# A change to a kernel

A Trainium2 kernel in raw Bass. Each change is traced through the code before it is run; then its result is given, and at the end why.

## The inputs

From the reference program:

~~~python
kernel_name = 'mk_seq_postln_d1_jaxref_r4_b56138'
_drawn_inputs = setup_inputs
def setup_inputs(seed: int=0):
    np.random.seed(seed)
    _w = jnp.asarray
    def _L0_attn_setup():
        import jax, jax.numpy as jnp
        import numpy as np
        import math
        D_MODEL = 512
        NUM_HEADS = 16
        HEAD_DIM = D_MODEL // NUM_HEADS
        key = jax.random.key(seed)
        k_x, k_wqkv, k_bqkv, k_wo, k_bo = jax.random.split(key, 5)
        B, S = (2, 512)
        scale = 1.0 / math.sqrt(D_MODEL)
        return {'x': jax.random.normal(k_x, (B, S, D_MODEL), dtype=jnp.float32), 'w_qkv': jax.random.normal(k_wqkv, (3 * D_MODEL, D_MODEL), dtype=jnp.float32) * scale, 'b_qkv': jax.random.normal(k_bqkv, (3 * D_MODEL,), dtype=jnp.float32) * 0.01, 'w_out': jax.random.normal(k_wo, (D_MODEL, D_MODEL), dtype=jnp.float32) * scale, 'b_out': jax.random.normal(k_bo, (D_MODEL,), dtype=jnp.float32) * 0.01}
    _L0_attn_in = _L0_attn_setup()
    def _L0_ffn_setup():
        import jax, jax.numpy as jnp
        import numpy as np
        ZERO_POINT = 128.0
        def _dequant(wq, scale):
            return (wq.astype(jnp.float32) - ZERO_POINT) * scale[:, None]
        key = jax.random.key(seed)
        ks = jax.random.split(key, 7)
        H, I = (512, 2048)
        B, S = (2, 512)
        hidden_state = jax.random.normal(ks[0], (B, S, H), dtype=jnp.float32)
        gate_w = jax.random.randint(ks[1], (I, H), 0, 64, dtype=jnp.int32)
        up_w = jax.random.randint(ks[2], (I, H), 0, 64, dtype=jnp.int32)
        down_w = jax.random.randint(ks[3], (H, I), 0, 64, dtype=jnp.int32)
        gate_scale = jax.random.uniform(ks[4], (I,), dtype=jnp.float32) * 0.02
        up_scale = jax.random.uniform(ks[5], (I,), dtype=jnp.float32) * 0.02
        down_scale = jax.random.uniform(ks[6], (H,), dtype=jnp.float32) * 0.02
        return {'hidden_state': hidden_state, 'gate_w': gate_w, 'gate_scale': gate_scale, 'up_w': up_w, 'up_scale': up_scale, 'down_w': down_w, 'down_scale': down_scale}
    _L0_ffn_in = _L0_ffn_setup()
    _d = {'L0_attn_x': _L0_attn_in['x'], 'L0_attn_w_qkv': _L0_attn_in['w_qkv'], 'L0_attn_b_qkv': _L0_attn_in['b_qkv'], 'L0_attn_w_out': _L0_attn_in['w_out'], 'L0_attn_b_out': _L0_attn_in['b_out'], 'L0_ffn_gate_w': _L0_ffn_in['gate_w'], 'L0_ffn_gate_scale': _L0_ffn_in['gate_scale'], 'L0_ffn_up_w': _L0_ffn_in['up_w'], 'L0_ffn_up_scale': _L0_ffn_in['up_scale'], 'L0_ffn_down_w': _L0_ffn_in['down_w'], 'L0_ffn_down_scale': _L0_ffn_in['down_scale']}
    _x0 = _d['L0_attn_x']
    _d['L0_attn_x'] = jax.random.normal(jax.random.fold_in(jax.random.key(seed), 1), (4, 512, 512), dtype=_x0.dtype)
    del _x0
    return _d
def setup_inputs(seed=0):
    import zlib
    import numpy as np
    out = dict(_drawn_inputs(seed))
    spreads = {}
    factors = {}
    for name, (base, spread) in spreads.items():
        noise = np.random.default_rng([zlib.crc32(name.encode()), seed]).standard_normal(out[name].shape)
        drawn = base * np.exp(spread * noise) if base else spread * noise
        out[name] = jnp.asarray(drawn.astype(out[name].dtype))
    for name, factor in factors.items():
        out[name] = (out[name] * factor).astype(out[name].dtype)
    return out
~~~

## The kernel

This version passes the check below. Parts that the changes do not touch are left out, as marked.

~~~python
import concourse.bass as bass
from concourse import mybir
from contextlib import ExitStack
from itertools import chain
def postln_block_kernel(nc: bass.Bass, x, w_qkv, b_qkv, w_out, b_out, gate_w, gate_scale, up_w, up_scale,
                        down_w, down_scale, out):
    F32, F32R, I32, U32 = mybir.dt.float32, mybir.dt.float32r, mybir.dt.int32, mybir.dt.uint32
    ALU, ACT = mybir.AluOpType, mybir.ActivationFunctionType
    P = 128
    B, S, D = x.shape
    HD = 32
    H = D // HD
    I = gate_w.shape[0]
    ND = D // P
    NT = S // P
    NI = I // P
    HG = P // HD
    NG = H // HG
    NE = 3 * D
    UNITS = NG * NT
    BLOCKS = NT * (NT + 1) // 2
    NORM_AT = 5
    STEPS = NT * HG
    PLACE_STEPS = [0, 2, 5, 7]
    X_STEPS = [8, 10, 12, 14]
    AHEAD = 2
    SCALE = float(HD) ** -0.5
    EPS = 1e-5
    ZERO_POINT = 128.0
    EXACT = 4096
    FLOOR = -3.0e38
    TPR = 4
    NROUND = (NE + D) // (P * TPR)
    STACK = 3 * HD
    STACK_DMAS = 6 * 16
    FRONT = ([("x", c) for c in range(ND)] + [("q", 0), ("k", 0)] + [("v", t) for t in range(NT)] +
             [("q", 1), ("k", 1)])
    def filling(first, ahead, g):
        jobs = [("q", g + 2), ("k", g + 2)] if ahead or g + 2 < NG else []
        if g == 0 and not first:
            return jobs + [("o", t) for t in range(NT)], [4, 5] * (STEPS // 2)
        if g == NG - 2 and ahead:
            return jobs + [("v", 0), ("v", 1)], [0, 0] + [3, 4] * 6 + [3, 3]
        if g == NG - 1 and ahead:
            return jobs + [("v", 2), ("v", 3)], [3] * STEPS
        if g == NG - 3:
            return jobs, [3] * 8 + [0] * 8
        return jobs, [2] * 12 + [0] * 4 if jobs else [0] * STEPS
    def filled(first, ahead):
        over = {}
        for g in range(NG):
            jobs, counts = filling(first, ahead, g)
            for n, job in enumerate(jobs):
                step = next(s for s in range(STEPS) if sum(counts[:s + 1]) >= 3 * ND * (n + 1))
                over.setdefault(g * STEPS + step + 1, []).append(job)
        return over
    def batch_jobs(first, ahead):
        jobs = []
        for g in range(NG):
            jobs += filling(first, ahead, g)[0]
            if g == NG - 3:
                jobs += [("x", c) for c in range(ND)]
            jobs += [("r", g)]
        return jobs if ahead else jobs + [("f", t) for t in range(NT)]
    IN_FIRST, PER_BATCH = len(batch_jobs(True, True)), len(batch_jobs(False, True))
    assert IN_FIRST % 2 == 0 and PER_BATCH % 2 == 0
    class Jobs:
        def __init__(self, batches, jobs, before):
            self.batches = batches
            self.place = {job: before + n for n, job in enumerate(jobs)}
        def bank(self, *job):
            return self.place[job] % 2
        def done(self, *job):
            return self.batches * (PER_BATCH // 2) + self.place[job] // 2 + 1
        def before_it(self, *job):
            return None if self.place[job] < 2 else self.done(*job) - 1
    front_jobs = Jobs(0, FRONT, 0)
    def jobs_of(b, first, ahead):
        if first:
            return Jobs(0, batch_jobs(True, ahead), len(FRONT))
        return Jobs(b - 1, batch_jobs(False, ahead), len(FRONT) + IN_FIRST)
    def jobs_before(b):
        return Jobs(b - 1, batch_jobs(False, True), len(FRONT) + IN_FIRST - PER_BATCH)
    y1_dram = nc.dram_tensor("y1_scratch", (B * S, D), F32, kind="Internal").ap()
    x_v = x.rearrange("b (t p) d -> b p t d", p=P)
    y1_v = y1_dram.rearrange("(b t p) d -> b p t d", p=P, t=NT)
    out_v = out.rearrange("b (t p) d -> b p t d", p=P)
    assert NI // TPR == B
    scan_v = [w.rearrange("(r t p) c -> r p t c", p=P, t=TPR) for w in (gate_w, up_w)] + [
        down_w.rearrange("(t p) (r c) -> r p t c", p=P, c=TPR * P)]
    gate_v = gate_w.rearrange("(i p) d -> i p d", p=P)
    up_v = up_w.rearrange("(i p) d -> i p d", p=P)
    down_v = down_w.rearrange("(t p) (r c) -> r t p c", p=P, c=TPR * P)
    FIRST_PIECES = [("g", 0), ("u", 0)] + [("d", 0, t) for t in range(ND)]
    def pieces_at(i):
        r, t = i // TPR + 1, i % TPR
        return ([("g", i + 1), ("u", i + 1)] if i + 1 < NI else []) + [("d", r, t) if r < NI // TPR else ("y", t)]
    PIECES = FIRST_PIECES + [p for i in range(NI) for p in pieces_at(i)]
    WEIGHTS = [p for p in PIECES if p[0] != "y"]
    INTS = 10
    HIDS = NT
    SHIFTS = 4
    TURNS = list(range(9)) + [("y", 0)] + list(range(9, 12)) + [("y", 2)] + list(range(12, NI))
    LAST = B - 1
    PER_SCAN = 2
    SCANS = len(scan_v) * PER_SCAN
    SCAN_STEPS = [2 * STEPS + 9, 2 * STEPS + 11, 3 * STEPS + 5, 3 * STEPS + 7]
    LATE_SCAN_STEPS = [2, 4]
    def of_batch(view, b):
        return view[bass.ds(b, 1)].rearrange("o p t d -> (o p) t d")
    ctx = ExitStack()
    with ctx:
        def sb(name, shape, dt=F32, where=ctx):
            return where.enter_context(nc.sbuf_tensor(name, shape, dt))
        def sem(name):
            return ctx.enter_context(nc.semaphore(name))
        def sem_pair(name):
            return [sem(f"{name}{i}") for i in range(2)]
        ident = sb("ident", [P, P])
        x_tok = sb("x_tok", [P, NT, D])
        xT_hi = sb("xT_hi", [P, ND, S], F32R)
        xT_lo = sb("xT_lo", [P, ND, S], F32R)
        z_tok = sb("z_tok", [P, NT, D])
        scan_rows = sb("scan_rows", [P, 1])
        scan_top = sb("scan_top", [1, 1])
        wide_flag = sb("wide_flag", [1, 1], I32)
        ln_stat = sb("ln_stat", [P, NT, 6])
        ln_mv = sb("ln_mv", [P, NT, 2])
        ln_var = sb("ln_var", [P, NT])
        ln_rstd = sb("ln_rstd", [P, NT])
        half_power = sb("half_power", [P, NT])
        att = ExitStack()
        q_stack = [sb(f"q_stack{i}", [STACK, HG, S], F32R, att) for i in range(2)]
        k_stack = [sb(f"k_stack{i}", [STACK, HG, S], F32R, att) for i in range(2)]
        wT_hi = sb("wT_hi", [P, ND, NE + D], F32R, att)
        wT_lo = sb("wT_lo", [P, ND, NE + D], F32R, att)
        q_hi = sb("q_hi", [P, S], F32R, att)
        q_lo = sb("q_lo", [P, S], F32R, att)
        k_hi = sb("k_hi", [P, S], F32R, att)
        k_lo = sb("k_lo", [P, S], F32R, att)
        v_tok = sb("v_tok", [P, NT, D], F32, att)
        v_next = sb("v_next", [P, NT, D], F32, att)
        attT_hi = sb("attT_hi", [P, NG, S], F32R, att)
        attT_lo = sb("attT_lo", [P, NG, S], F32R, att)
        causal = sb("causal", [P, S], F32, att)
        row_max = sb("row_max", [P, NT, HG], F32, att)
        neg_max = sb("neg_max", [P, NT, HG], F32, att)
        row_sum = sb("row_sum", [P, NT, HG], F32, att)
        inv_sum = sb("inv_sum", [P, 2, NT, HG], F32, att)
        inv_wide = sb("inv_wide", [P, NT + 1, HG, HD], F32, att)
        invT = sb("invT", [P, S], F32, att)
        attT = sb("attT", [P, S], F32, att)
# ... lines 153 to 158 left out
        P_WIDTH = [(qb + 1) * P for qb in range(NT)]
        P_FIRST = [HG * sum(P_WIDTH[:qb]) for qb in range(NT)]
# ... lines 161 to 191 left out
        bank = [ctx.enter_context(nc.psum_tensor(f"bank{i}", [P, 512], F32)) for i in range(8)]
# ... lines 193 to 263 left out
        def wait_alone(eng, sem, value):
            value = eng.to_reg(value) if not isinstance(value, int) else value
            eng.wait_ge(consts_ready, 1)
            eng.wait_ge(sem, value)
        def turns_of(ahead):
            return TURNS if ahead else list(range(NI))
        def piece_place(piece, weights):
            gateT, upT, downT = weights
            kind, n = piece[:2]
            if kind == "g":
                return gateT[:, :, n * P:(n + 1) * P]
            if kind == "u":
                return upT[:, :, n * P:(n + 1) * P]
            if kind == "d":
                return downT[:, TPR * n:TPR * (n + 1), piece[2] * P:(piece[2] + 1) * P]
            return yT_next[:, n, :].rearrange("p (t q) -> p t q", t=NT)
        def piece_evicted(piece):
            if piece[0] == "y":
                return yT_kept, piece[1] + 1
            return fw_placed, WEIGHTS.index(piece) + 1
        def evict_block(eng, parity, b, n, copy):
            eng.wait_ge(pT_full, b * (NG * BLOCKS) + n + 1)
            copy(probsT[:, n % 2, :, :], pT[parity][:, :].rearrange("p (j q) -> p j q", j=HG)).then_inc(
                pT_evicted[parity], 1)
        def wide_place(g, qb):
            return qb if qb else NT * (g % 2)
        def block_of(u, kb):
            g, qb = divmod(u, NT)
            return g * BLOCKS + qb * (qb + 1) // 2 + kb
        def by_row(wT, first):
            return wT[:, :, bass.ds(first, P)].rearrange("p c (d j) -> p c j d", j=HG)
# ... lines 295 to 297 left out
            def load_w(r):
                src = w_qkv[r * TPR * P:(r + 1) * TPR * P, :] if r < NE // (TPR * P) else w_out
                sp.dma_start(w_stage[r], src.rearrange("(s p) d -> p s d", p=P)).then_inc(w_loaded[r], 16)
# ... lines 301 to 314 left out
            def stack(jobs, b, r):
                wait_alone(sp, pj_drained[jobs.bank("k", r)], jobs.done("k", r))
                if r >= 2:
                    wait_alone(sp, score_full, b * (UNITS * HG) + (r - 1) * (NT * HG))
                for n, (qs, ks) in enumerate(((q_hi, k_hi), (q_hi, k_lo), (q_lo, k_hi))):
                    to = slice(HD * n, HD * (n + 1))
                    sp.dma_start(q_stack[r % 2][to, :, :].bitcast(F32), qs[:, :].bitcast(F32)).then_inc(stacked, 16)
                    sp.dma_start(k_stack[r % 2][to, :, :].bitcast(F32), ks[:, :].bitcast(F32)).then_inc(stacked, 16)
            stack(front_jobs, 0, 0)
            stack(front_jobs, 0, 1)
            def store_y1(b):
                for t in range(NT):
                    wait_alone(sp, y1_done, b * NT + t + 1)
                    sp.dma_start(of_batch(y1_v, b)[:, t, :], z_tok[:, t, :]).then_inc(y1_stored, 16)
            def load_scan(b, k):
                if k > 0:
                    wait_alone(sp, scanned, b * SCANS + k * PER_SCAN)
                sp.dma_start(x_tok[:, :, :].bitcast(I32), of_batch(scan_v[k], b)).then_inc(scan_loaded, 16)
# ... lines 333 to 360 left out
            def load_piece(m):
                kind, n = WEIGHTS[m][:2]
                if m >= INTS:
                    sp.wait_ge(fw_shifted, m - INTS + 1)
                src = gate_v[n] if kind == "g" else up_v[n] if kind == "u" else down_v[n, WEIGHTS[m][2]]
                sp.dma_start(w_int[:, m % INTS, :], src).then_inc(fw_loaded[m % INTS], 16)
# ... lines 367 to 380 left out
            def store_out(b):
                for t in range(NT):
                    wait_alone(sp, out_done, b * NT + t + 1)
                    sp.dma_start(of_batch(out_v, b)[:, t, :], z_tok[:, t, :]).then_inc(out_stored, 16)
            def ffn_batch(b, ahead):
                if ahead:
                    wait_alone(sp, yT_kept, b * ND)
                    sp.dma_start(x_tok[:, :, :], of_batch(y1_v, b + 1)).then_inc(y_loaded, 16)
                store_out(b - 1)
                wait_alone(sp, out_stored, b * (16 * NT))
                sp.dma_start(z_tok[:, :, :], of_batch(y1_v, b)).then_inc(r_loaded, 16)
# ... lines 392 to 408 left out
            def root(b, var, rstd):
                pool.wait_ge(var, b + 1)
                nc.gpsimd.tensor_tensor(ln_rstd[:, :], ln_var[:, :], half_power[:, :], ALU.pow).then_inc(rstd, 1)
            def apply_norm(b, t):
                if t == 0:
                    root(b, var_done, rstd_done)
                    wait_alone(pool, rstd_done, b + 1)
                nc.gpsimd.tensor_scalar(z_tok[:, t, :], z_tok[:, t, :], ln_mv[:, t, 0:1], ln_rstd[:, t:t + 1],
                                        ALU.subtract, ALU.mult).then_inc(y1_done, 1)
            def att_lo(b, g):
                pool.wait_ge(att_hi_done, b * NG + g + 1)
                nc.gpsimd.tensor_tensor(attT_lo[:, g, :], attT[:, :], attT_hi[:, g, :].bitcast(F32),
                                        ALU.subtract).then_inc(att_ready, 1)
            def batch(b, first):
                for u in range(UNITS):
                    g, qb = divmod(u, NT)
                    wait_alone(pool, inv_done, b * UNITS + u + 1)
                    nc.gpsimd.tensor_copy(inv_wide[:, wide_place(g, qb), :, :],
                                          inv_sum[:, g % 2, qb, :].unsqueeze(2).broadcast_to((P, HG, HD))).then_inc(inv_widened, 1)
                    if g > 0 and qb == 0:
                        att_lo(b, g - 1)
                    if NORM_AT <= u < NORM_AT + NT and not first:
                        apply_norm(b - 1, u - NORM_AT)
                    if u == UNITS - 2:
                        pool.wait_ge(z_loaded, b * 16 + 16)
                        for t in range(NT):
                            last = nc.gpsimd.tensor_tensor(z_tok[:, t, :], z_tok[:, t, :], bias_o[:, :], ALU.add)
                        last.then_inc(res_ready, 1)
                att_lo(b, NG - 1)
            batch(0, True)
            with pool.Fori(1, B) as b:
                batch(b, False)
            pool.wait_ge(scan_rows_done, 1)
            nc.gpsimd.tensor_reduce(scan_top[:, :], scan_rows[:, :], mybir.AxisListType.XYZWC, ALU.max).then_inc(scan_top_done, 1)
            pool.wait_ge(scan_top_done, 1)
            nc.gpsimd.tensor_scalar(wide_flag[:, :], scan_top[:, :], 0.0, None, ALU.is_gt).then_inc(scan_done, 1)
            for t in range(NT):
                apply_norm(B - 1, t)
            with pool.Fori(0, B - 1) as b:
                root(b, var2_done, rstd2_done)
            for t in range(NT):
                pool.wait_ge(var2_done, B + t)
                nc.gpsimd.tensor_tensor(ln_rstd[:, t:t + 1], ln_var[:, t:t + 1], half_power[:, t:t + 1],
                                        ALU.pow).then_inc(rstd2_done, 1)
        @block.scalar
        def _(act):
            act.wait_ge(consts_ready, 1)
            nc.scalar.activation(ln_rstd[:, :], half_power[:, :], ACT.Exp).then_inc(pT_evicted[0], 1)
            with act.Fori(0, NROUND // 2) as r:
                for s in range(TPR):
                    act.wait_ge(w_full, r * TPR + s + 1)
                    nc.scalar.activation(by_row(wT_hi, r * (TPR * P) + s * P),
                                         w_bank[s][:, :].rearrange("p (c j d) -> p c j d", c=ND, j=HG),
                                         ACT.Copy).then_inc(w_hi_done, 1)
            act.wait_ge(bias_loaded, 16 * (HG + 2))
            def x_hi(jobs, c):
                act.wait_ge(pj_full[jobs.bank("x", c)], jobs.done("x", c))
                nc.scalar.activation(xT_hi[:, c, :], pj[jobs.bank("x", c)][:, :], ACT.Copy).then_inc(x_hi_done, 1)
            def qk_hi(jobs, b, kind, r):
                n = "qk".index(kind)
                act.wait_ge(pj_full[jobs.bank(kind, r)], jobs.done(kind, r))
                if r >= 1:
                    act.wait_ge(stacked, (b * NG + r) * STACK_DMAS)
                chunk = n * NG + r % NG
                nc.scalar.activation((q_hi, k_hi)[n][:, :], pj[jobs.bank(kind, r)][:, :], ACT.Identity,
                                     bias=bias_qk[:, chunk:chunk + 1]).then_inc(qk_hi_done, 1)
            def exponentials(b, u, j):
                act.wait_ge(neg_done, b * UNITS + u + 1)
                qb = u % NT
                nc.scalar.activation(probs[qb][:, j, :], probs[qb][:, j, :], ACT.Exp, bias=neg_max[:, qb, j:j + 1],
                                     scale=SCALE, accum_out=row_sum[:, qb, j:j + 1]).then_inc(exp_done, 1)
            def place_values(b, first, t):
                if not first:
                    act.wait_ge(pv_full, b * NG)
                jobs = front_jobs if first else jobs_before(b)
                act.wait_ge(pj_drained[jobs.bank("v", t)], jobs.done("v", t))
                nc.scalar.activation(v_tok[:, t, :], v_next[:, t, :], ACT.Copy).then_inc(v_placed, 1)
            def keep_inverse(jobs, b, g):
                act.wait_ge(pj_full[jobs.bank("r", g)], jobs.done("r", g))
                nc.scalar.activation(invT[:, :], pj[jobs.bank("r", g)][:, :], ACT.Copy).then_inc(inv_kept, 1)
            def att_hi(jobs, b, g):
                act.wait_ge(pj_drained[jobs.bank("r", g)], jobs.done("r", g))
                nc.scalar.activation(attT_hi[:, g, :], attT[:, :], ACT.Copy).then_inc(att_hi_done, 1)
            for c in range(ND):
                x_hi(front_jobs, c)
            for r in range(2):
                if r == 1:
                    with act.Fori(NROUND // 2, NROUND) as r2:
                        for s in range(TPR):
                            act.wait_ge(w_full, r2 * TPR + s + 1)
                            nc.scalar.activation(wT_hi[:, :, bass.ds(r2 * (TPR * P) + s * P, P)],
                                                 w_bank[s][:, :].rearrange("p (c e) -> p c e", c=ND),
                                                 ACT.Copy).then_inc(w_hi_done, 1)
                for kind in "qk":
                    qk_hi(front_jobs, 0, kind, r)
                    if r == 1 and kind == "q":
                        for j in range(HG):
                            exponentials(0, 0, j)
            def scan(b, n):
                act.wait_ge(scan_loaded, (b * len(scan_v) + n // PER_SCAN + 1) * 16)
                if n or not (isinstance(b, int) and b == 0):
                    act.wait_ge(scanned, b * SCANS + n)
                w = NT // PER_SCAN
                t = n % PER_SCAN * w
                nc.scalar.activation(scan_excess[:, :], x_tok[:, t:t + w, :].rearrange("p t d -> p (t d)").bitcast(U32),
                                     ACT.Relu, bias=minus_exact[:, 0:1],
                                     accum_out=scan_sums[:, bass.ds(b * SCANS + n, 1)]).then_inc(scanned, 1)
            def batch(b, first, ahead):
                jobs, over = jobs_of(b, first, ahead), filled(first, ahead)
                for u in range(UNITS):
                    g, qb = divmod(u, NT)
                    for j in range(HG):
                        s = qb * HG + j
                        for kind, n in over.get(u * HG + j, []):
                            if kind in "qk":
                                qk_hi(jobs, b, kind, n)
                        if j <= qb and block_of(u, j) % 2 == 0:
                            evict_block(act, 0, b, block_of(u, j),
                                        lambda o, i: nc.scalar.activation(o, i, ACT.Copy))
                        if j < HG // 2 and (ahead or u + 1 < UNITS):
                            exponentials(b, u + 1, 2 * j)
                            exponentials(b, u + 1, 2 * j + 1)
                        if u * HG + j == 1 and not first:
                            att_hi(jobs_before(b), b - 1, NG - 1)
                        if u * HG + j in PLACE_STEPS[0 if first else 1:]:
                            place_values(b, first, PLACE_STEPS.index(u * HG + j))
                        if g > 0 and s == 0:
                            keep_inverse(jobs, b, g - 1)
                        if g > 0 and s == 2:
                            att_hi(jobs, b, g - 1)
                        if g == NG - 3 and s in X_STEPS:
                            x_hi(jobs, X_STEPS.index(s))
                        if u * HG + j in LATE_SCAN_STEPS and not first:
                            scan(b - 1, len(SCAN_STEPS) + LATE_SCAN_STEPS.index(u * HG + j))
                        if u * HG + j in SCAN_STEPS:
                            scan(b, SCAN_STEPS.index(u * HG + j))
                keep_inverse(jobs, b, NG - 1)
                if ahead:
                    place_values(b + 1, False, 0)
                else:
                    att_hi(jobs, b, NG - 1)
                for n in range(len(SCAN_STEPS), 0 if ahead else SCANS):
                    scan(b, n)
            batch(0, True, True)
            with act.Fori(1, B - 1) as b:
                batch(b, False, True)
            batch(B - 1, False, False)
            def evict_piece(n, weights):
                act.wait_ge(piece_full, n + 1)
                nc.scalar.activation(piece_place(PIECES[n], weights),
                                     piece_bank[n % 2][:, :].rearrange("p (c e) -> p c e", c=TPR),
                                     ACT.Copy).then_inc(piece_evicted(PIECES[n])[0], 1)
            def gate_out(b, i, bank):
                act.wait_ge(gate_full, b * NI + i + 1)
                nc.scalar.activation(silu[:, i % 2, :], bank[:, :], ACT.Silu,
                                     scale=g_scale[:, i:i + 1]).then_inc(silu_done, 1)
            def hidden_hi(b, i):
                act.wait_ge(hid_done, b * NI + i + 1)
                nc.scalar.activation(hid_hi[:, i % HIDS, :], hid[:, i % 2, :], ACT.Copy).then_inc(hid_hi_done, 1)
            def y_hi(b):
                act.wait_ge(up_full, (b + 1) * NI)
                for c in range(ND):
                    act.wait_ge(yT_kept, b * ND + c + 1)
                    nc.scalar.activation(xT_hi[:, c, :], yT_next[:, c, :], ACT.Copy).then_inc(yT_hi_done, 1)
            def first_batch(weights):
                for n in range(len(FIRST_PIECES)):
                    evict_piece(n, weights)
                act.wait_ge(scales_loaded, 48)
                n = len(FIRST_PIECES)
                for i in range(NI):
                    gate_out(0, i, gate_acc[0])
                    evict_piece(n, weights)
                    hidden_hi(0, i)
                    for m in range(1, len(pieces_at(i))):
                        evict_piece(n + m, weights)
                    n += len(pieces_at(i))
            act.wait_ge(scan_done, 1)
            wide = act.value_load(wide_flag[0:1, 0:1], min_val=0, max_val=1)
            with act.If(wide < 1):
                first_batch(exact_weights)
            with act.If(wide > 0):
                first_batch(wide_weights)
            y_hi(0)
            def ffn_batch(b, ahead):
                turns = turns_of(ahead)
                for n, i in enumerate(turns):
                    if isinstance(i, tuple):
                        for c in (i[1], i[1] + 1):
                            act.wait_ge(yT_full, (b - 1) * ND + c + 1)
                            nc.scalar.activation(yT_next[:, c, :], (gate_acc, up_acc)[c % 2][n % 2][:, :],
                                                 ACT.Copy).then_inc(yT_kept, 1)
                    else:
                        gate_out(b, i, gate_acc[n % 2])
                        hidden_hi(b, i)
                if ahead:
                    y_hi(b)
            with act.Fori(1, B - 1) as b:
                ffn_batch(b, True)
            ffn_batch(B - 1, False)
        @block.vector
        def _(dve):
            nc.vector.memset(ln_stat[:, :, :], 0.0).then_inc(pT_evicted[1], 1)
            nc.vector.memset(ln_mv[:, :, :], 0.0).then_inc(d_done, 1)
            with dve.Fori(0, NROUND // 2) as r:
                for s in range(TPR):
                    first = r * (TPR * P) + s * P
                    dve.wait_ge(w_hi_done, r * TPR + s + 1)
                    nc.vector.tensor_tensor(by_row(wT_lo, first),
                                            w_bank[s][:, :].rearrange("p (c j d) -> p c j d", c=ND, j=HG),
                                            by_row(wT_hi, first).bitcast(F32), ALU.subtract).then_inc(w_free, 1)
            dve.wait_ge(bias_loaded, 16 * (HG + 2))
            dve.wait_ge(consts_ready, 1)
            def x_lo(jobs, count, c):
                dve.wait_ge(x_hi_done, count + c + 1)
                nc.vector.tensor_tensor(xT_lo[:, c, :], pj[jobs.bank("x", c)][:, :], xT_hi[:, c, :].bitcast(F32),
                                        ALU.subtract).then_inc(pj_drained[jobs.bank("x", c)], 1)
            def qk_lo(jobs, b, kind, r):
                n = "qk".index(kind)
                chunk = n * NG + r % NG
                dve.wait_ge(qk_hi_done, (b * NG + r) * 2 + n + 1)
                nc.vector.scalar_tensor_tensor(
                    out=(q_lo, k_lo)[n][:, :], in0=pj[jobs.bank(kind, r)][:, :], scalar=bias_qk[:, chunk:chunk + 1],
                    in1=(q_hi, k_hi)[n][:, :].bitcast(F32), op0=ALU.add,
                    op1=ALU.subtract).then_inc(pj_drained[jobs.bank(kind, r)], 1)
            def values(jobs, t):
                dve.wait_ge(pj_full[jobs.bank("v", t)], jobs.done("v", t))
                nc.vector.tensor_tensor(v_next[:, t, :], pj[jobs.bank("v", t)][:, :], bias_v[:, :],
                                        ALU.add).then_inc(pj_drained[jobs.bank("v", t)], 1)
            def tile_max(b, u, j):
                qb = u % NT
                w = P_WIDTH[qb]
                wait_alone(dve, score_full, (b * UNITS + u) * HG + j + 1)
                nc.vector.tensor_tensor_reduce(
                    out=probs[qb][:, j, :], in0=score[j % 2][:, 0:w], in1=causal[:, S - w:S], scale=1.0, scalar=FLOOR,
                    op0=ALU.add, op1=ALU.max, accum_out=row_max[:, qb, j:j + 1]).then_inc(max_done, 1)
            def negate_max(b, u):
                qb = u % NT
                dve.wait_ge(max_done, (b * UNITS + u + 1) * HG)
                nc.vector.tensor_scalar(neg_max[:, qb, :], row_max[:, qb, :], -SCALE, None, ALU.mult).then_inc(neg_done, 1)
            def inverse_sum(b, u):
                qb = u % NT
                dve.wait_ge(exp_done, (b * UNITS + u + 1) * HG)
                nc.vector.reciprocal(inv_sum[:, u // NT % 2, qb, :], row_sum[:, qb, :]).then_inc(inv_done, 1)
            def normalise(jobs, b, g):
                dve.wait_ge(inv_kept, b * NG + g + 1)
                dve.wait_ge(pv_full, b * NG + g + 1)
                nc.vector.tensor_tensor(attT[:, :], pv_acc[g % 2][:, :], invT[:, :], ALU.mult).then_inc(pj_drained[jobs.bank("r", g)], 1)
            def statistics(b, t, stat, mv):
                nc.vector.bn_stats(ln_stat[:, t, :], z_tok[:, t, :]).then_inc(stat, 1)
                wait_alone(dve, stat, b * NT + t + 1)
                nc.vector.bn_aggr(ln_mv[:, t, :], ln_stat[:, t, :]).then_inc(mv, 1)
            def variance(b, mv, var):
                dve.wait_ge(mv, (b + 1) * NT)
                nc.vector.tensor_scalar(ln_var[:, :], ln_mv[:, :, 1], EPS, None, ALU.add).then_inc(var, 1)
            def apply_norm(b, t, rstd, done):
                dve.wait_ge(rstd, b + 1)
                nc.vector.tensor_scalar(z_tok[:, t, :], z_tok[:, t, :], ln_mv[:, t, 0:1], ln_rstd[:, t:t + 1],
                                        ALU.subtract, ALU.mult).then_inc(done, 1)
# ... lines 667 to 684 left out
            def outputs(jobs, kind, b, t):
                dve.wait_ge(pj_full[jobs.bank(kind, t)], jobs.done(kind, t))
                if t == 0:
                    dve.wait_ge(res_ready, b + 1)
                nc.vector.tensor_tensor(z_tok[:, t, :], pj[jobs.bank(kind, t)][:, :], z_tok[:, t, :],
                                        ALU.add).then_inc(pj_drained[jobs.bank(kind, t)], 1)
            def output_statistics(jobs, kind, b, t):
                dve.wait_ge(pj_drained[jobs.bank(kind, t)], jobs.done(kind, t))
                statistics(b, t, stat_done, mv_done)
            def shift_piece(m):
                dve.wait_ge(fw_loaded[m % INTS], 16 * (m // INTS + 1))
                if m >= SHIFTS:
                    dve.wait_ge(piece_full, PIECES.index(WEIGHTS[m - SHIFTS]) + 1)
                nc.vector.tensor_scalar(w_shift[:, m % SHIFTS, :], w_int[:, m % INTS, :], -ZERO_POINT, None,
                                        ALU.add).then_inc(fw_shifted, 1)
            def take(jobs, b, over):
                for kind, n in over:
                    if kind == "v":
                        values(jobs, n)
                    if kind == "o":
                        outputs(jobs, kind, b - 1, n)
            def batch(b, first, ahead):
                jobs, over = jobs_of(b, first, ahead), filled(first, ahead)
                for u in range(UNITS):
                    g, qb = divmod(u, NT)
                    for j in range(HG):
                        s = qb * HG + j
                        take(jobs, b, over.get(u * HG + j, []))
                        if ahead or u + AHEAD < UNITS:
                            tile_max(b, u + AHEAD, j)
                        if j <= qb and block_of(u, j) % 2 == 1:
                            evict_block(dve, 1, b, block_of(u, j), nc.vector.tensor_copy)
                        if j == 2 and (ahead or u + 1 < UNITS):
                            inverse_sum(b, u + 1)
                        if g > 0 and s == 1:
                            normalise(jobs, b, g - 1)
                        for kind, n in over.get(u * HG + j, []):
                            if kind in "qk":
                                qk_lo(jobs, b, kind, n)
                            if kind == "o":
                                output_statistics(jobs, kind, b - 1, n)
                        if g == NG - 3 and s - 1 in X_STEPS:
                            x_lo(jobs, (b + 1) * ND, X_STEPS.index(s - 1))
                    if ahead or u + AHEAD < UNITS:
                        negate_max(b, u + AHEAD)
# ... lines 730 to 745 left out
            def hidden(b, i, bank):
                dve.wait_ge(up_full, b * NI + i + 1)
                dve.wait_ge(silu_done, b * NI + i + 1)
                nc.vector.scalar_tensor_tensor(out=hid[:, i % 2, :], in0=bank[:, :], scalar=u_scale[:, i:i + 1],
                                               in1=silu[:, i % 2, :], op0=ALU.mult, op1=ALU.mult).then_inc(hid_done, 1)
                dve.wait_ge(hid_hi_done, b * NI + i + 1)
                nc.vector.tensor_tensor(hid_lo[:, i % HIDS, :], hid[:, i % 2, :], hid_hi[:, i % HIDS, :].bitcast(F32),
                                        ALU.subtract).then_inc(hid_ready, 1)
            def y_lo(b):
                for c in range(ND):
                    dve.wait_ge(yT_hi_done, b * ND + c + 1)
                    nc.vector.tensor_tensor(xT_lo[:, c, :], yT_next[:, c, :], xT_hi[:, c, :].bitcast(F32),
                                            ALU.subtract).then_inc(yT_done, 1)
            def drain_down(b, t):
                dve.wait_ge(down_full, (b + 1) * NI - (NT - 1 - t if isinstance(b, int) and b == LAST else 0))
                nc.vector.tensor_tensor(d_scaled[:, t, :], down_acc[t][:, :], d_scale[:, :], ALU.mult).then_inc(d_done, 1)
            def add_residual(b, t):
                dve.wait_ge(d_done, b * NT + t + 2)
                nc.vector.tensor_tensor(z_tok[:, t, :], d_scaled[:, t, :], z_tok[:, t, :], ALU.add).then_inc(z2_done, 1)
                dve.wait_ge(z2_done, b * NT + t + 1)
                statistics(b, t, stat2_done, mv2_done)
            def finish(b):
                dve.wait_ge(r_loaded, b * 16 + 16)
                for t in range(NT):
                    add_residual(b, t)
                    yield
                variance(b, mv2_done, var2_done)
                yield
                for t in range(NT):
                    apply_norm(b, t, rstd2_done, out_done)
                    yield
# ... lines 777 to 790 left out
            def ffn_batch(b, ahead):
                steps = finish(b - 1)
                for n, i in enumerate(turns_of(ahead)):
                    if not isinstance(i, tuple):
                        hidden(b, i, up_acc[n % 2])
                        next(steps, None)
                if ahead:
                    y_lo(b)
                    for t in range(NT):
                        drain_down(b, t)
# ... lines 801 to 813 left out
        def _(pe):
            pe.wait_ge(consts_ready, 1)
            def transpose_weights(r):
                for s in range(TPR):
                    pe.wait_ge(w_loaded[r] if r else w_first[s], 16)
                    if r >= 1:
                        pe.wait_ge(w_free, (r - 1) * TPR + s + 1)
                    for c in range(ND):
                        last = nc.tensor.transpose(w_bank[s][:, c * P:(c + 1) * P], w_stage[r][:, s, c * P:(c + 1) * P],
                                                   ident[:, :])
                    last.then_inc(w_full, 1)
            def bank_for(jobs, *job):
                if jobs.before_it(*job) is not None:
                    pe.wait_ge(pj_drained[jobs.bank(*job)], jobs.before_it(*job))
                return pj[jobs.bank(*job)]
            def transpose_x(jobs, b, c):
                if c == 0:
                    pe.wait_ge(x_loaded, b * 16 + 16)
                acc = bank_for(jobs, "x", c)
                for t in range(NT):
                    last = nc.tensor.transpose(acc[:, t * P:(t + 1) * P], x_tok[:, t, c * P:(c + 1) * P], ident[:, :])
                last.then_inc(pj_full[jobs.bank("x", c)], 1)
# ... lines 836 to 847 left out
                        last = nc.tensor.matmul(acc[:, :], wT_lo[:, c, e], xT_hi[:, c, :], start=False, stop=final)
                        if final:
                            last.then_inc(pj_full[jobs.bank(kind, r)], 1)
                        yield
            def project_values(jobs, t):
                acc = bank_for(jobs, "v", t)
                tok = slice(t * P, (t + 1) * P)
                for c in range(ND):
                    for n, (a, w) in enumerate(((xT_hi, wT_hi), (xT_hi, wT_lo), (xT_lo, wT_hi))):
                        last = nc.tensor.matmul(acc[:, :], a[:, c, tok], w[:, c, 2 * D:3 * D], start=c == 0 and n == 0,
                                                stop=c == ND - 1 and n == 2)
                        if c == ND - 1 and n == 2:
                            last.then_inc(pj_full[jobs.bank("v", t)], 1)
                        yield
            def scores(b, u, j):
                r, qb = divmod(u, NT)
                n = (b * UNITS + u) * HG + j
                w = P_WIDTH[qb]
                if qb == 0 and j == 0:
                    pe.wait_ge(stacked, (b * NG + r + 1) * STACK_DMAS)
                if u > 0 or j >= 2:
                    pe.wait_ge(max_done, n - 1)
                nc.tensor.matmul(score[j % 2][:, 0:w], q_stack[r % 2][:, j, qb * P:(qb + 1) * P],
                                 k_stack[r % 2][:, j, 0:w], start=True, stop=True).then_inc(score_full, 1)
            def transpose_block(b, u, kb):
                n = block_of(u, kb)
                qb = u % NT
                pe.wait_ge(pT_evicted[n % 2], b * (NG * BLOCKS // 2) + n // 2 + 1)
                for j in range(HG):
                    if kb == 0:
                        pe.wait_ge(exp_done, (b * UNITS + u) * HG + j + 1)
                    last = nc.tensor.transpose(pT[n % 2][:, j * P:(j + 1) * P], probs[qb][:, j, kb * P:(kb + 1) * P],
                                               ident[:, :])
                last.then_inc(pT_full, 1)
            def weighted_values(jobs, first, b, u, kb):
                n = block_of(u, kb)
                g, qb = divmod(u, NT)
                if qb == 0 and not (first and g < 2):
                    old, r = (jobs, g - 2) if g >= 2 else (jobs_before(b), g - 2 + NG)
                    pe.wait_ge(pj_drained[old.bank("r", r)], old.done("r", r))
                if g == 0 and kb == qb:
                    pe.wait_ge(v_placed, b * NT + kb + 1)
                pe.wait_ge(pT_evicted[n % 2], b * (NG * BLOCKS // 2) + n // 2 + 2)
                for j in range(HG):
                    h = g * HG + j
                    last = nc.tensor.matmul(pv_acc[g % 2][j * HD:(j + 1) * HD, qb * P:(qb + 1) * P],
                                            v_tok[:, kb, h * HD:(h + 1) * HD], probsT[:, n % 2, j, :],
                                            start=kb == 0, stop=kb == qb)
                if qb == NT - 1 and kb == qb:
                    last.then_inc(pv_full, 1)
            def transpose_inverse(jobs, b, g):
                acc = bank_for(jobs, "r", g)
                pe.wait_ge(inv_widened, b * UNITS + (g + 1) * NT)
                for qb in range(NT):
                    last = nc.tensor.transpose(acc[:, qb * P:(qb + 1) * P],
                                               inv_wide[:, wide_place(g, qb), :, :].rearrange("p j d -> p (j d)"), ident[:, :])
                last.then_inc(pj_full[jobs.bank("r", g)], 1)
            for r in range(NROUND // 2):
                transpose_weights(r)
            for c in range(ND):
                transpose_x(front_jobs, 0, c)
            pe.wait_ge(w_free, NROUND // 2 * TPR)
            for _ in project(front_jobs, front_jobs, 0):
                pass
            for r in range(NROUND // 2, NROUND):
                transpose_weights(r)
            pe.wait_ge(w_free, NROUND * TPR)
            for t in range(NT):
                for _ in project_values(front_jobs, t):
                    pass
            work = project(front_jobs, None, 1)
            for u in range(AHEAD):
                for j in range(HG):
                    scores(0, u, j)
                    for _ in range(3):
                        next(work)
            next(work, None)
            def project_out(jobs, kind, b, t):
                acc = bank_for(jobs, kind, t)
                tok = slice(t * P, (t + 1) * P)
                for c in range(NG):
                    if t == 0:
                        pe.wait_ge(att_ready, b * NG + c + 1)
                    for n, (a, w) in enumerate(((attT_hi, wT_hi), (attT_hi, wT_lo), (attT_lo, wT_hi))):
                        last = nc.tensor.matmul(acc[:, :], a[:, c, tok], w[:, c, NE:NE + D], start=c == 0 and n == 0,
                                                stop=c == NG - 1 and n == 2)
                        if c == NG - 1 and n == 2:
                            last.then_inc(pj_full[jobs.bank(kind, t)], 1)
                        yield
            def batch(b, first, ahead):
                jobs = jobs_of(b, first, ahead)
                waiting = None
                for u in range(UNITS):
                    g, qb = divmod(u, NT)
                    if qb == 0:
                        spread, counts = filling(first, ahead, g)
                        work = chain(project(jobs, jobs if g + 2 == NG else None, g + 2) if spread else [],
                                     *(project_out(jobs, "o", b - 1, t) for kind, t in spread if kind == "o"),
                                     *(project_values(jobs, t) for kind, t in spread if kind == "v"))
                    for j in range(HG):
                        s = qb * HG + j
                        if ahead or u + AHEAD < UNITS:
                            scores(b, u + AHEAD, j)
                        if j <= qb:
                            transpose_block(b, u, j)
                        if waiting:
                            weighted_values(jobs, first, b, *waiting)
                        waiting = (u, j) if j <= qb else None
                        for _ in range(counts[s]):
                            next(work)
                        if g == NG - 3 and s in X_STEPS:
                            transpose_x(jobs, b + 1, X_STEPS.index(s))
                    if qb == NT - 1:
                        transpose_inverse(jobs, b, g)
                weighted_values(jobs, first, b, *waiting)
                if not ahead:
                    for t in range(NT):
                        for _ in project_out(jobs, "f", b, t):
                            pass
            batch(0, True, True)
            with pe.Fori(1, B - 1) as b:
                batch(b, False, True)
            batch(B - 1, False, False)
            def ffn(w_gate, w_up, w_down, form):
                last_jobs = jobs_of(B - 1, False, False)
                def transpose_y(b, c, acc):
                    if c == 0:
                        pe.wait_ge(y_loaded, b * 16)
                    for t in range(NT):
                        last = nc.tensor.transpose(acc[:, t * P:(t + 1) * P], x_tok[:, t, c * P:(c + 1) * P], ident[:, :])
                    return last
                def transpose_piece(n):
                    piece = PIECES[n]
                    if n >= 2:
                        pe.wait_ge(*piece_evicted(PIECES[n - 2]))
                    acc = piece_bank[n % 2]
                    if piece[0] == "y":
                        transpose_y(1, piece[1], acc).then_inc(piece_full, 1)
                        return
                    m = WEIGHTS.index(piece)
                    pe.wait_ge(fw_shifted, m + 1)
                    for c in range(TPR):
                        last = nc.tensor.transpose(acc[:, c * P:(c + 1) * P], w_shift[:, m % SHIFTS, c * P:(c + 1) * P],
                                                   ident[:, :])
                    last.then_inc(piece_full, 1)
                def gate_up(b, i, n, arrived):
                    cols = slice(i * P, (i + 1) * P)
                    for kind, w, acc, full in (("g", w_gate, gate_acc, gate_full), ("u", w_up, up_acc, up_full)):
                        if isinstance(b, int) and b == 0:
                            pe.wait_ge(*piece_evicted((kind, i)))
                        for c in range(ND):
                            if i == 0 and kind == "g":
                                arrived(c)
                            nc.tensor.matmul(acc[n][:, :], w[:, c, cols], form(xT_hi[:, c, :]), start=c == 0, stop=False)
                            last = nc.tensor.matmul(acc[n][:, :], w[:, c, cols], form(xT_lo[:, c, :]), start=False, stop=c == ND - 1)
                        last.then_inc(full, 1)
                def down_block(b, i, t):
                    tok = slice(t * P, (t + 1) * P)
                    nc.tensor.matmul(down_acc[t][:, :], form(hid_hi[:, i % HIDS, tok]), w_down[:, i, :], start=i == 0, stop=False)
                    return nc.tensor.matmul(down_acc[t][:, :], form(hid_lo[:, i % HIDS, tok]), w_down[:, i, :], start=False,
                                            stop=i == NI - 1)
                def down(b, i):
                    pe.wait_ge(hid_ready, b * NI + i + 1)
                    if i == 0:
                        pe.wait_ge(d_done, b * NT + 1)
                    for t in range(NT):
                        last = down_block(b, i, t)
                    last.then_inc(down_full, 1)
                for t in range(NT - 2, NT):
                    pe.wait_ge(pj_drained[last_jobs.bank("f", t)], last_jobs.done("f", t))
                n = 0
                for piece in FIRST_PIECES:
                    transpose_piece(n)
                    n += 1
                for i in range(NI):
                    if i >= 1:
                        pe.wait_ge(hid_done, i)
                    gate_up(0, i, 0, lambda c: pe.wait_ge(pj_drained[last_jobs.bank("x", c)], last_jobs.done("x", c)))
                    for piece in pieces_at(i)[:-1]:
                        transpose_piece(n)
                        n += 1
                    if i >= 1:
                        if (i - 1) % TPR == 0:
                            pe.wait_ge(*piece_evicted(("d", (i - 1) // TPR, ND - 1)))
                        down(0, i - 1)
                    transpose_piece(n)
                    n += 1
                down(0, NI - 1)
                pe.wait_ge(yT_kept, ND)
                def ffn_batch(b, ahead):
                    turns = turns_of(ahead)
                    for n, i in enumerate(turns):
                        if n >= 2:
                            before = turns[n - 2]
                            if isinstance(before, tuple):
                                pe.wait_ge(yT_kept, b * ND + before[1] + 2)
                            else:
                                pe.wait_ge(hid_done, b * NI + before + 1)
                        if isinstance(i, tuple):
                            for c in (i[1], i[1] + 1):
                                transpose_y(b + 1, c, (gate_acc, up_acc)[c % 2][n % 2]).then_inc(yT_full, 1)
                            continue
                        gate_up(b, i, n % 2, lambda c: pe.wait_ge(yT_done, (b - 1) * ND + c + 1))
                        if i >= 1 and (ahead or i - 1 < NI - NT):
                            down(b, i - 1)
                    if ahead:
                        down(b, NI - 1)
                with pe.Fori(1, B - 1) as b:
                    ffn_batch(b, True)
                ffn_batch(B - 1, False)
                for t in range(2):
                    for i in range(NI - NT, NI - 1):
                        pe.wait_ge(hid_ready, LAST * NI + i + 1)
                        down_block(LAST, i, t)
                pe.wait_ge(hid_ready, LAST * NI + NI)
# ... lines 1063 to 1068 left out
            with pe.If(wide < 1):
                ffn(*exact_weights, lambda operand: operand)
            with pe.If(wide > 0):
                ffn(*wide_weights, lambda operand: operand.bitcast(F32))
_INS = ['L0_attn_x', 'L0_attn_w_qkv', 'L0_attn_b_qkv', 'L0_attn_w_out', 'L0_attn_b_out', 'L0_ffn_gate_w',
        'L0_ffn_gate_scale', 'L0_ffn_up_w', 'L0_ffn_up_scale', 'L0_ffn_down_w', 'L0_ffn_down_scale']
def kernel(**inputs):
# ... lines 1076 to 1081 left out
    for name in _INS:
        a = _np.ascontiguousarray(inputs[name])
        arrays[f"in_{name}_dram"] = a
        args.append(nc.dram_tensor(f"in_{name}_dram", a.shape, _mybir.dt.from_np(a.dtype), kind="ExternalInput").ap())
    shape = inputs['L0_attn_x'].shape
    args.append(nc.dram_tensor("out_0_dram", shape, _mybir.dt.float32, kind="ExternalOutput").ap())
# ... lines 1088 to 1091 left out
~~~

## The check

Each version is built for the chip and then run in the instruction-level simulator with its race detector on. The run must end, and the outputs must be finite and agree with the reference within bounds. A version can fail by a data race, a semaphore race, a deadlock, NaN or inf, wrong values, a read of memory that it has not written, or a refusal by the build. The simulator fills memory that was never written with NaN and refuses most reads of bytes that still belong to an earlier tile.

## Change 1, to the kernel above

~~~diff
--- before.py
+++ after.py
@@ -22,7 +22,7 @@
     NORM_AT = 5
     STEPS = NT * HG
     PLACE_STEPS = [0, 2, 5, 7]
-    X_STEPS = [8, 10, 12, 14]
+    X_STEPS = [9, 11, 13, 14]
     AHEAD = 2
     SCALE = float(HD) ** -0.5
     EPS = 1e-5
@@ -44,7 +44,7 @@
         if g == NG - 1 and ahead:
             return jobs + [("v", 2), ("v", 3)], [3] * STEPS
         if g == NG - 3:
-            return jobs, [3] * 8 + [0] * 8
+            return jobs, [2] * 12 + [0] * 4
         return jobs, [2] * 12 + [0] * 4 if jobs else [0] * STEPS
     def filled(first, ahead):
         over = {}
~~~

### Trace

1. The diff has two hunks.
 - `X_STEPS` goes from `[8, 10, 12, 14]` to `[9, 11, 13, 14]`. It places `transpose_x` on PE, `x_hi` on ACT and `x_lo` on DVE (one step later) within group g = NG-3. It touches the `pj` banks, `pj_full`, `pj_drained`, `x_hi_done` and `xT_hi`/`xT_lo`.
 - In `filling`, the counts for g == NG-3 go from `[3] * 8 + [0] * 8` to `[2] * 12 + [0] * 4`. They pace the PE matmuls of q3 and k3 and, through `filled`, the steps where ACT and DVE drain those jobs.

2. Constants: D = 512 and P = 128, so ND = NT = NI/4 = 4. H = 16, HG = 4, NG = 4, STEPS = 16, and NG-3 = 1. In group 1 the job list is `[("q", 3), ("k", 3)]`, as g + 2 = 3 < NG. Each job has 3*ND = 12 matmuls, 24 in all. The new counts also sum to 24, so does `next(work)` run out? It is called 24 times for the 24 matmuls the old counts drew, so the generator is not overrun. Part of `project` is left out; the yield count is taken from the old total.

3. `filled` with the new counts: `sum(counts[:s + 1]) >= 12` first holds at s = 5, so q3 goes to key 16 + 5 + 1 = 22 (s = 6 of group 1). For n = 1, 24 is reached at s = 11, so k3 goes to key 16 + 11 + 1 = 28 (s = 12). Formerly k3 was at key 24 (s = 8), the same step as x0, with the qk drain earlier in the ACT step than `x_hi`.

4. Job places in batch 0: FRONT has 4 + 2 + 4 + 2 = 12 entries. `batch_jobs(True, True)` then gives q2 12, k2 13, r0 14, q3 15, k3 16, x0 17, x1 18, x2 19, x3 20, r1 21. Banks are place % 2: q3 1, k3 0, x0 1, x1 0. done values are place // 2 + 1: q3 8, k3 9, x0 9, x1 10. The diff does not change the order of places, and the assertion on even counts is unaffected.

5. x0 on PE at s = 9: k3 is still accumulating in bank 0 (8 of 12 matmuls issued). Does x0 overwrite it? x0 uses bank 1 and waits on `pj_drained[1] >= 8`, which is q3's drain. ACT issues `qk_hi` for q3 at s = 6 and DVE `qk_lo` at s = 6, both ahead of their s = 9 or 10 work. ACT `x_hi(0)` at s = 9 then gets `pj_full[1]` >= 9. This access is ordered.

6. x1 on PE at s = 11: the last two k3 matmuls are issued in that step, then `transpose_x(jobs, b + 1, 1)`. `bank_for` does `pe.wait_ge(pj_drained[0], 9)`, since `before_it` of x1 is 10 - 1 = 9. That ninth increment is k3's `qk_lo`, `.then_inc(pj_drained[jobs.bank(kind, r)], 1)`. PE stops here until k3 is drained.

7. Who drains k3? DVE at s = 12: `qk_lo` begins with `dve.wait_ge(qk_hi_done, (b * NG + r) * 2 + n + 1)` = 3*2 + 1 + 1 = 8 for b = 0. The eighth increment comes from ACT `qk_hi` for k3, issued only from `over.get(u * HG + j, [])` at key 28, s = 12.

8. What precedes that on ACT? At s = 11, `if g == NG - 3 and s in X_STEPS: x_hi(jobs, X_STEPS.index(s))` calls x_hi(1), which does `act.wait_ge(pj_full[0], 10)`. The tenth increment of `pj_full[0]` is x1's own transpose on PE (k3 gives the ninth). ACT runs its stream in order (the Trainium skill states strict FIFO for ScalarE), so `qk_hi` of k3 cannot pass it.

9. Is there an escape? The circle is: ACT x_hi(1) waits for PE x1; PE x1 waits for DVE `qk_lo` of k3; that waits for ACT `qk_hi` of k3, which lies behind x_hi(1). Could another increment raise `pj_drained[0]` to 9? Bank 0 jobs in place order are one per count, and places 0 to 14 supply eight. x1's own drain is the tenth. No other bank-0 job before place 18 exists, so the wait cannot be met. No timing breaks the loop.

10. Remaining places: x2 at s = 13 and x3 at s = 14, with `x_lo` at s - 1 in X_STEPS, so DVE takes them at s = 14 and 15. These fit inside the group but are never reached. The later k3 stacking feeds scores of u = 12, issued from u = 10, which would also be in time.

11. Weighing: no bank is overwritten, as `bank_for` holds x1 back. That same wait forms a certain cycle of ACT, PE and DVE in batch 0, group 1, on every schedule, before any output is stored. The forecast is a hang.

Verdict before the run: it deadlocks (chance of passing: 2 in 100).

### Result

The version deadlocked.

~~~text
DeadlockException: Deadlock detected!
simulate(): machine quiescent with 22 timeline(s) still parked — deadlock:
  core 0 I-2686: parked on SemWait { wait: SyncWait { sync_type: semaphore, id: 124, ant_name: Some("score_full"), wait_mode: sem_ge_imm, wait_value: Some(37), wait_reg: None }, receive_overhead_ns: 7 }
  core 0 I-5104: parked on SemWait { wait: SyncWait { sync_type: semaphore, id: 119, ant_name: Some("pj_drained0"), wait_mode: sem_ge_imm, wait_value: Some(9), wait_reg: None }, receive_overhead_ns: 29 }
  core 0 I-577: parked on SemWait { wait: SyncWait { sync_type: semaphore, id: 128, ant_name: Some("inv_done"), wait_mode: sem_ge_imm, wait_value: Some(9), wait_reg: None }, receive_overhead_ns: 35 }
[cut]
~~~

## Trying a fix

Steps 6 to 8 found it: `pj_drained0` at 9 matches PE's x1 at s = 11. `score_full` 37 is `tile_max(0, 9, 0)` at s = 12; `inv_done` 9 is Pool at u = 8. The message is cut. Moving x1 to s = 12 lets k3's `qk_hi` run first.

~~~diff
--- before.py
+++ after.py
@@ -23,5 +23,5 @@
     STEPS = NT * HG
     PLACE_STEPS = [0, 2, 5, 7]
-    X_STEPS = [9, 11, 13, 14]
+    X_STEPS = [11, 12, 13, 14]
     AHEAD = 2
     SCALE = float(HD) ** -0.5
~~~

At s = 12 ACT runs k3's `qk_hi` before `x_hi(1)`, and DVE's `qk_lo` then frees bank 0 for x1. x0, moved to s = 11, follows every k3 matmul, so `xT_hi` is replaced only after its last old read. x2 and x3 wait for drains at s = 12 and 13, which precede them. The left-out SP order is a small risk: `score_full` 37 shows that batch 0's x0 passed, and later batches likely match. Chance of passing: 90 in 100.

The patched version passed the check.

The run confirms that x1 at s = 12 removes the deadlock in the simulator; the patched version was not run on a chip. It cures the fault and keeps the new counts, giving up the overlap of x0 with k3's last matmuls. Moving x0 from s = 9 to 11 was not tested alone, and the failing run had passed x0. The remark on later batches guessed at left-out SP lines.

## Why change 1 failed

The rule, from `bank_for` and the job places: nothing that the drain of a job needs may stand, on its engine, behind the next job of that bank or behind a wait for that job. Before the change, `[3] * 8 + [0] * 8` put k3's drain at s = 8, ahead of x1 at s = 10.

A shorter circle needs no ACT: at s = 12 DVE runs `tile_max` before `qk_lo` of k3, and PE issues that score only at its own s = 12, behind x1. At s = 12 in the patched version, `scores` stands before `transpose_x` on PE, and `qk_hi` before `x_hi` on ACT, so both circles open. The Trainium skill gives DVE and ACT strict FIFO queues and PE matmuls in program order, so a chip would hang on the failing version as well.

The trace in hindsight. Steps 6 to 9 decided it: the places, the done values 8, 9, 9 and 10, key 28 and `qk_hi_done` = 8 all hold when recounted.

Step 7 is incomplete: it passes over the `tile_max` that DVE meets at s = 12 before `qk_lo`, so it misses that PE and DVE already close a circle without ACT. The ACT circle of step 9 also follows from the code, but the printed part of the message shows no wait that is ACT's. The line on `pj_drained0` names no engine, and SP's `stack` of k3 waits for the same count, so that line alone does not single out PE. Step 2 leaned on the partly unprinted `project` for 12 matmuls per job. The pass of the patched version, with the counts unchanged, bears out that the new pacing itself was sound and that the place of x1 was the fault.

To carry over. When matmul pacing or the step of a job sharing a ping-pong PSUM bank is moved, recompute the step at which the earlier job of that bank is drained, and check that nothing the drain needs stands, on any engine, behind the later job or behind a wait for it, counting waits that stand before the drain in the same step.
